# A change to a kernel

A Trainium2 kernel in raw Bass. Each change is traced through the code before it is run; then its result is given, and at the end why.

## The inputs

From the reference program:

~~~python
kernel_name = 'mk_gps_d1_gnn_r8_e12f5e'
~~~

The reference program's inputs, by name, type and shape:

~~~text
x: float32 [1250, 512]
src: int32 [41250]
dst: int32 [41250]
L0_gnn_W_self: float32 [512, 512]
L0_gnn_W_neigh: float32 [512, 512]
L0_gnn_b: float32 [512]
L0_mix_W_qkv: float32 [1536, 512]
L0_mix_b_qkv: float32 [1536]
L0_mix_W_out: float32 [512, 512]
L0_mix_b_out: float32 [512]
L0_ffn_router_w1: float32 [128, 512]
L0_ffn_router_b1: float32 [128]
L0_ffn_router_w2: float32 [8, 128]
L0_ffn_router_b2: float32 [8]
L0_ffn_norm_s_w: float32 [512]
L0_ffn_norm_s_b: float32 [512]
L0_ffn_norm_t_w: float32 [512]
L0_ffn_norm_t_b: float32 [512]
L0_ffn_sp_in_w: float32 [4, 1536, 512]
L0_ffn_sp_in_b: float32 [4, 1536]
L0_ffn_sp_out_w: float32 [4, 512, 512]
L0_ffn_sp_out_b: float32 [4, 512]
L0_ffn_tq_w: float32 [4, 512, 512]
L0_ffn_tq_b: float32 [4, 512]
L0_ffn_tk_w: float32 [4, 512, 512]
L0_ffn_tk_b: float32 [4, 512]
L0_ffn_tv_w: float32 [4, 512, 512]
L0_ffn_tv_b: float32 [4, 512]
L0_ffn_tp_w: float32 [4, 512, 512]
L0_ffn_tp_b: float32 [4, 512]
L0_ffn_cross_in_w: float32 [1536, 512]
L0_ffn_cross_in_b: float32 [1536]
L0_ffn_cross_out_w: float32 [512, 512]
L0_ffn_cross_out_b: float32 [512]
L0_ffn_norm_mlp_w: float32 [512]
L0_ffn_norm_mlp_b: float32 [512]
L0_ffn_mlp_w1: float32 [2048, 512]
L0_ffn_mlp_b1: float32 [2048]
L0_ffn_mlp_w2: float32 [512, 2048]
L0_ffn_mlp_b2: float32 [512]
~~~

## The kernel

This version passes the check below. Parts that the changes do not touch are left out, as marked.

~~~python
import numpy as np
from contextlib import ExitStack
import concourse.bass as bass
from concourse import mybir
F32 = mybir.dt.float32
F32R = mybir.dt.float32r
F16 = mybir.dt.float16
BF16 = mybir.dt.bfloat16
I32 = mybir.dt.int32
ACT = mybir.ActivationFunctionType
ALU = mybir.AluOpType
AX = mybir.AxisListType
NODES, D, HEADS, EXPERTS = 1250, 512, 8, 4
HD = D // HEADS
SCALE = HD ** -0.5
TOK = 125
NT = NODES // TOK
FB = D // 128
NP = 418
TP = 3 * NP
# ... lines 21 to 23 left out
NCH = EDGES // (ET * CH)
EPC = ET * CH
WIN = 32
NW = 40
# ... lines 28 to 31 left out
EPS = 1e-5
MLPQ = 4
BLK = FB * 128
V_GNN, V_MIX, V_MIXO = 0, 4, 16
V_SW, V_SB, V_TW, V_TB = 20, 24, 28, 32
V_CIN, V_COUT, V_MW, V_MB, V_M1, V_M2, V_R1 = 36, 48, 52, 56, 60, 76, 80
NVEC = 81
def slots_of(lengths):
    out = []
# ... lines 41 to 47 stand in the diff
        if SLOTS[k - d] == SLOTS[k]:
            return d
    return None
def since_in_loop(base, length, passes, r):
# ... lines 52 to 58 stand in the diff
AGG_OF, AGG_BANK = [0, 2, 3, 4], [0, 0, 3, 0]
RING = 4
OUT_BANK = 4
T_BANK, T_BANKS = 5, 3
AHEAD = 3
def score_plan(causal):
    plan, at = [], 1
    for n in range(2 * NT):
# ... lines 67 to 80 left out
        at = (at + count) % RING
# ... lines 82 to 84 left out
    for bank, first, n in pieces:
# ... lines 86 to 90 left out
def build(nc, A, out):
    ctx = ExitStack()
    with ctx:
        def sem(name):
            return ctx.enter_context(nc.semaphore(name))
        place = {"end": -(-nc.sbuf_base // 64) * 64}
        def sb(name, shape, dt, pos=None):
            pos = place["end"] if pos is None else pos
            size = 2 if dt in (F16, BF16) else 4
            for s in shape[1:]:
                size *= s
            place["end"] = pos + -(-size // 64) * 64
            assert place["end"] <= nc.sbuf_usable_end, name
            return nc.alloc_sbuf_tensor_at(name, shape, dt, offset=pos)
        ident = sb("ident", [128, 128], F32)
        identb = sb("identb", [128, 128], BF16)
        causal_mask = sb("causal_mask", [TOK, 3 * TOK], BF16)
        vecs = sb("vecs", [128, NVEC], F32)
# ... lines 109 to 112 left out
        w_raw = sb("w_raw", [128, 3, BLK], F32)
        w_hi = sb("w_hi", [128, 3, BLK], F32R)
        w_lo = sb("w_lo", [128, 3, BLK], F32R)
        xa_at = place["end"]
        xa_hi = sb("xa_hi", [128, FB, TP], F32R)
        xa_lo = sb("xa_lo", [128, FB, TP], F32R)
        xb_at = place["end"]
        xb_hi = sb("xb_hi", [128, FB, TP], F32R)
        xb_lo = sb("xb_lo", [128, FB, TP], F32R)
        feat_at = place["end"]
        feat = sb("feat", [128, FB, TP], F32)
        work_at = place["end"]
        tok_a = sb("tok_a", [TOK, NT, D], F32, work_at)
# ... lines 126 to 163 left out
        tok_b = sb("tok_b", [TOK, NT, D], F32, tok_b_at)
# ... lines 165 to 171 left out
        mean_col = sb("mean_col", [TOK, 1], F32)
        pooled = sb("pooled", [128, FB], F32)
        route = sb("route", [1, 64], F32)
# ... lines 175 to 181 stand in the diff
        q_stack = sb("q_stack", [128, 2, TP], F32R, work_at)
        k_hi = sb("k_hi", [128, 2, TP], F32R)
        k_lo = sb("k_lo", [128, 2, TP], F32R)
        v_feat = sb("v_feat", [128, TP], F32)
        v_tok = sb("v_tok", [TOK, NT, 2, 128], F32R)
        probs = sb("probs", [TOK, PROBS, NODES], F32)
        pt_hi = sb("pt_hi", [TOK, PT, 4 * TOK], F32R)
# ... lines 189 to 194 stand in the diff
        d_xt = nc.dram_tensor("d_xt", [2, 128, FB, TP], F32, kind="Internal").ap()
        s_const = sem("s_const")
        s_constv = sem("s_constv")
# ... lines 198 to 201 left out
        s_w_raw = [sem(f"s_w_raw{i}") for i in range(3)]
        s_w_split = sem("s_w_split")
        s_w_hi = sem("s_w_hi")
        s_w_used = sem("s_w_used")
        s_tr = sem("s_tr")
# ... lines 207 to 211 left out
        s_tmp = sem("s_tmp")
# ... lines 213 to 236 left out
        s_mixout = sem("s_mixout")
        s_x1 = sem("s_x1")
        s_st = sem("s_st")
# ... lines 240 to 246 stand in the diff
        s_route = sem("s_route")
        s_route_act = sem("s_route_act")
        s_ld_ev = sem("s_ld_ev")
# ... lines 250 to 268 left out
        s_o_half = sem("s_o_half")
        s_o = sem("s_o")
        s_xc_hi = sem("s_xc_hi")
# ... lines 272 to 295 stand in the diff
        NBATCH = [2 * sum(g + 1 if c else 5 for g in range(5)) for _, _, c in ATT]
        DELAY = [1, 0, 1]
        DELAY_DVE = [0, 0, 0]
# ... lines 299 to 351 left out
        def _(sp):
# ... lines 353 to 357 left out
            def weights(k, slot, ago, source):
                if ago is not None:
                    sp.wait_ge(s_w_split, k - ago + 1)
                sp.dma_start(w_raw[:, slot, :], source).then_inc(s_w_raw[slot], 16)
            def block_of(name, index):
                return A[name][bass.ds(index, 1), :, :].rearrange("o p n -> (o p) n")
# ... lines 364 to 386 left out
            for a, (name, base, _) in enumerate(ATT):
# ... lines 388 to 399 left out
                if a == 0:
                    sp.wait_ge(s_tr_act, 24)
                    sp.wait_ge(s_tmp, 24)
                    sp.dma_start(d_xt[0], f32(xb_hi[:, :, :])).then_inc(s_xt_st, 16)
                    sp.dma_start(d_xt[1], f32(xb_lo[:, :, :])).then_inc(s_xt_st, 16)
# ... lines 405 to 408 left out
                for j in range(4):
                    k = base + 12 + j
                    weights(k, SLOTS[k], since(k), block_of("w_" + name, first + 12 + j))
                if a == 0:
                    sp.wait_ge(s_w_used, base + 12)
# ... lines 414 to 432 stand in the diff
            pool.memset(ident[:, :], 0.0).then_inc(s_const, 1)
            pool.wait_ge(s_const, 1)
            pool.affine_select(out=ident[:, :], in_=ident[:, :], compare_op=ALU.not_equal, fill=1.0, base=0,
# ... lines 436 to 444 left out
            def carry_wait(column=20):
                return pool.tensor_tensor(pool_tick[:, column:column + 1], pool_tick[:, 21:22], pool_tick[:, 22:23], ALU.add)
            pool.memset(pool_tick[:, :], 0.0).then_inc(s_const, 1)
            pool.wait_ge(s_const, 9)
            def split(k, slot, ago, count):
                pool.wait_ge(s_w_raw[slot], 16 * count)
                if ago is not None:
                    pool.wait_ge(s_w_used, k - ago + 1)
                carry_wait()
# ... lines 454 to 459 stand in the diff
            def split_at(k):
                split(k, SLOTS[k], since(k), nth(k))
            def split_loop(base, length, i, r):
                per_pass = sum(x % 3 == r % 3 for x in range(length))
                split(base + length * i + r, r % 3, since_in_loop(base, length, 4, r), nth(base + r) + per_pass * i)
# ... lines 465 to 471 left out
            pool.wait_ge(s_x1, NT)
            pool.memset(mean_col[:, :], 1.0 / NODES).then_inc(s_const, 1)
            pool.iota(expert_no_i[:, :], [[0, 2], [1, EXPERTS]], base=-100, channel_multiplier=0).then_inc(s_const, 1)
            for a, (_, base, causal) in enumerate(ATT):
# ... lines 476 to 478 left out
                def prob(n, i):
                    pool.wait_ge(s_recip, 20 * (4 * a + i) + n + 1)
                    carry_wait(n)
                    p = probs[:, n % PROBS, 0:plan[n][0]]
                    pool.tensor_scalar(p, p, stats[:, n % PROBS, 7:8], 1.0, ALU.mult, ALU.mult).then_inc(s_prob, 1)
                with pool.Fori(0, 3) as i:
                    for n in range(10):
                        prob(n, i)
                    for r in range(3):
                        split_loop(base, 3, i + 1, r)
                    for n in range(10, 20):
                        prob(n, i)
# ... lines 491 to 503 stand in the diff
            flat = lambda ap: ap.rearrange("p (a n) -> p a n", a=3)
            act.wait_ge(s_constv, 2)
            def ln_root(n):
                act.wait_ge(s_ln, 8 * n + 3)
                act.activation(ln_r[:, 1, :], ln_r[:, 0, :], ACT.Sqrt).then_inc(s_ln_sqrt, 1)
            def banks_to_feature(base, targets):
                m = base
                for t0, nt in TB:
                    for f in range(FB):
                        act.wait_ge(s_tr, m + 1)
                        for x, (dst, sc, bi) in enumerate(targets):
                            o = dst[:, f, t0 * TOK:(t0 + nt) * TOK]
                            src = ps[:, 6 + m % 2, 0:nt * TOK]
                            if sc is None:
                                ins = act.activation(o, src, ACT.Copy)
                            else:
                                ins = act.activation(o, src, ACT.Identity, scale=vecs[:, sc + f:sc + f + 1],
                                                     bias=vecs[:, bi + f:bi + f + 1])
                        ins.then_inc(s_tr_act, 1)
                        m += 1
            ln_root(0)
            banks_to_feature(0, [(xa_hi, None, None)])
            act.activation(small[:, 6:7], small[:, 5:6], ACT.Copy).then_inc(s_win_free, 2)
# ... lines 527 to 542 left out
            with act.Fori(0, 4) as i:
                def mix_in(dst, bank, r, s):
                    act.wait_ge(s_w_used, W_MIX + 3 * i + (r + 1))
                    act.activation(flat(dst[:, :]), wide(bank), ACT.Identity,
                                   bias=vecs[:, bass.ds(V_MIX + 4 * r + i, 1)]).then_inc(s, 1)
# ... lines 548 to 568 left out
            for a, (name, base, causal) in enumerate(ATT):
# ... lines 570 to 574 left out
                with act.Fori(0, 4) as i:
                    P = 4 * a + i
                    act.wait_ge(s_w_used, base + 3 * i + 1)
                    for h in range(2):
                        lo = 64 * h
                        act.activation(flat(k_hi[lo:lo + 64, h, :]), ps[lo:lo + 64, 0:3, 0:NP], ACT.Identity,
                                       bias=bias[lo:lo + 64, bass.ds(b0 + i, 1)]).then_inc(s_k_hi, 1)
                    act.wait_ge(s_w_used, base + 3 * i + 2)
                    for h in range(2):
                        lo = 64 * h
                        act.activation(flat(q_stack[lo:lo + 64, h, :]), ps[lo:lo + 64, 3:6, 0:NP], ACT.Identity,
                                       bias=bias[lo:lo + 64, bass.ds(b0 + 4 + i, 1)]).then_inc(s_q_hi, 1)
# ... lines 587 to 594 left out
                    def half_out(g):
# ... lines 596 to 600 left out
                        act.activation(o_half[64 * h:64 * h + 64, :], ps[64 * (1 - h):64 * (1 - h) + 64, OUT_BANK, 0:2 * TOK],
                                       ACT.Copy).then_inc(s_o_half, 1)
                    act.wait_ge(s_w_used, base + 3 * i + 3)
                    v_bias = bias[:, bass.ds(b0 + 8 + i, 1)]
                    act.activation(v_feat[:, 2 * NP:TP], ps[:, 0, 0:NP], ACT.Identity, bias=v_bias)
                    act.activation(v_feat[:, 0:2 * NP].rearrange("p (a n) -> p a n", a=2), ps[:, 6:8, 0:NP],
                                   ACT.Identity, bias=v_bias).then_inc(s_v, 1)
# ... lines 608 to 618 left out
                    for what, m, g, b in order_behind(a, DELAY[a]):
                        if what == "s":
                            exps(m)
                        if what == "t":
                            act.wait_ge(s_pt, BASE_B[a] + nb * i + (m + 1))
                            if m >= PT:
                                act.wait_ge(s_pv, BASE_B[a] + nb * i + (m - PT + 1))
                            act.activation(pt_hi[:, m % PT, :], ps[0:TOK, T_BANK + m % T_BANKS, 0:4 * TOK], ACT.Copy)\
# ... lines 627 to 634 stand in the diff
                        act.wait_ge(s_xt_st, 32)
                        act.wait_ge(s_w_used, base + 12 + j + 1)
                        act.activation(flat(xb_hi[:, j, :]), wide(3 * (j % 2)), ACT.Identity,
                                       bias=sp_vecs[:, 12 + j:13 + j]).then_inc(s_pj_a, 1)
# ... lines 639 to 663 stand in the diff
            flat = lambda ap: ap.rearrange("p (a n) -> p a n", a=3)
            dve.memset(f32(xa_hi[:, :, NODES:TP]), 0.0)
            dve.memset(f32(xa_lo[:, :, NODES:TP]), 0.0)
            dve.memset(small[:, :], 0.0).then_inc(s_constv, 1)
            dve.wait_ge(s_const, 2)
            dve.tensor_copy(identb[:, :], ident[:, :]).then_inc(s_constv, 1)
            def norm(n, src, dst):
                for t in range(NT):
                    ins = dve.bn_stats(ln_stats[:, t, :], src[:, t, :])
                ins.then_inc(s_ln, 1)
                dve.wait_ge(s_ln, 8 * n + 1)
                for t in range(NT):
                    ins = dve.bn_aggr(ln_mv[:, t, :], ln_stats[:, t, :])
                ins.then_inc(s_ln, 1)
                dve.wait_ge(s_ln, 8 * n + 2)
                v, r, q, h = (ln_r[:, x, :] for x in range(4))
                dve.tensor_scalar(v, ln_mv[:, :, 1], EPS, None, ALU.add).then_inc(s_ln, 1)
                dve.wait_ge(s_ln_sqrt, n + 1)
                dve.reciprocal(q, r).then_inc(s_ln, 1)
                dve.wait_ge(s_ln, 8 * n + 4)
                dve.tensor_tensor(h, q, q, ALU.mult).then_inc(s_ln, 1)
                dve.wait_ge(s_ln, 8 * n + 5)
                dve.tensor_tensor(h, h, v, ALU.mult).then_inc(s_ln, 1)
                dve.wait_ge(s_ln, 8 * n + 6)
                dve.tensor_scalar(h, h, -0.5, 1.5, ALU.mult, ALU.add).then_inc(s_ln, 1)
                dve.wait_ge(s_ln, 8 * n + 7)
                dve.tensor_tensor(r, q, h, ALU.mult).then_inc(s_ln, 1)
                dve.wait_ge(s_ln, 8 * n + 8)
                for t in range(NT):
                    dve.tensor_scalar(dst[:, t, :], src[:, t, :], ln_mv[:, t, 0:1], ln_r[:, 1, t:t + 1],
                                      ALU.subtract, ALU.mult).then_inc(s_ln_done, 1)
            def banks_to_feature(base, targets):
                m = base
                for t0, nt in TB:
                    for f in range(FB):
                        dve.wait_ge(s_tr_act, m - GAP[base] + 1)
                        span = slice(t0 * TOK, (t0 + nt) * TOK)
                        src = ps[:, 6 + m % 2, 0:nt * TOK]
                        if targets[0][2] is None:
# ... lines 703 to 709 stand in the diff
                                ins = dve.tensor_scalar(norm_tmp[:, x, 0:nt * TOK], src, vecs[:, sc + f:sc + f + 1],
                                                        vecs[:, bi + f:bi + f + 1], ALU.mult, ALU.add)
                            ins.then_inc(s_tr_dve, 1)
                            dve.wait_ge(s_tr_dve, m - GAP[base] + 1)
                            for x, (hi, lo, sc, bi) in enumerate(targets):
                                ins = dve.tensor_tensor(lo[:, f, span], norm_tmp[:, x, 0:nt * TOK], f32(hi[:, f, span]),
                                                        ALU.subtract)
                                ins.then_inc(s_tmp, 1)
                        m += 1
# ... lines 719 to 865 left out
            for a, (name, base, causal) in enumerate(ATT):
# ... lines 867 to 871 left out
                with dve.Fori(0, 4) as i:
# ... lines 873 to 924 left out
                    for what, m, g, b in order_behind(a, DELAY_DVE[a]):
# ... lines 926 to 928 left out
                        if what == "t":
# ... lines 930 to 936 left out
                            dve.tensor_tensor(pt_lo[:, m % PT, :], ps[0:TOK, T_BANK + m % T_BANKS, 0:4 * TOK],
                                              f32(pt_hi[:, m % PT, :]), ALU.subtract).then_inc(s_pt_lo, 1)
                        if what == "o":
# ... lines 940 to 945 stand in the diff
                        .then_inc(s_xc_lo, 1)
                for j in range(FB):
                    bank = wide(3 * (j % 2))
                    if name == "sp":
                        dve.wait_ge(s_pj_a, j + 1)
                        dve.scalar_tensor_tensor(flat(xb_lo[:, j, :]), bank, sp_vecs[:, 12 + j:13 + j],
                                                 flat(f32(xb_hi[:, j, :])), ALU.add, ALU.subtract).then_inc(s_pj_d, 1)
                    if name == "tp":
                        dve.wait_ge(s_w_used, base + 12 + j + 1)
                        if j:
                            dve.wait_ge(s_pj_d, 4 + 3 * j)
                        dve.scalar_tensor_tensor(flat(proj_tmp[:, :]), bank, tp_vecs[:, 12 + j:13 + j],
                                                 flat(f32(xa_hi[:, j, :])), ALU.add, ALU.add).then_inc(s_pj_d, 1)
                        dve.wait_ge(s_pj_d, 4 + 3 * j + 1)
                        dve.tensor_tensor(proj_tmp[:, :], proj_tmp[:, :], f32(xa_lo[:, j, :]), ALU.add).then_inc(s_pj_d, 1)
# ... lines 961 to 992 stand in the diff
                pe.wait_ge(s_w_split, k + 1)
                parts = ((w_hi, x_hi), (w_hi, x_lo), (w_lo, x_hi))
                for c in range(FB):
                    for n, (w, x) in enumerate(parts):
                        for p in range(3):
                            ins = pe.matmul(ps[:, (bank + p) % 8, 0:NP], w[:, slot, 128 * c:128 * c + 128],
                                            x[:, c, NP * p:NP * p + NP], start=(first and c == 0 and n == 0),
                                            stop=(last and c == FB - 1 and n == 2))
                ins.then_inc(s_w_used, 1)
            def to_feature(base, norm_no, src):
                m = base
                for t0, nt in TB:
                    pe.wait_ge(s_ln_done, NT * norm_no + t0 + nt)
                    for f in range(FB):
                        if m - base >= 2:
                            pe.wait_ge(s_tr_dve, TRD[base] + (m - base) - 1)
                        for t in range(nt):
                            ins = pe.transpose(ps[:, 6 + m % 2, t * TOK:(t + 1) * TOK],
                                               src[:, t0 + t, 128 * f:128 * f + 128], ident[0:TOK, 0:TOK])
                        ins.then_inc(s_tr, 1)
                        m += 1
            def to_nodes(base, readers, read_base):
                for t in range(NT):
                    if t >= 2:
                        pe.wait_ge(readers, read_base + t - 1)
                    for f in range(FB):
                        ins = pe.transpose(ps[0:TOK, 6 + t % 2, 128 * f:128 * f + 128],
                                           feat[:, f, t * TOK:(t + 1) * TOK], ident[:, :])
                    ins.then_inc(s_tr, 1)
# ... lines 1022 to 1136 left out
            for a, (name, base, causal) in enumerate(ATT):
# ... lines 1138 to 1147 left out
                with pe.Fori(0, 4) as i:
# ... lines 1149 to 1188 left out
                    for what, m, g, b in order(a):
# ... lines 1190 to 1202 left out
                        if what == "p":
                            pe.wait_ge(s_pt_lo, BASE_B[a] + nb * i + (m + 1))
                            if b == 0 and g >= 1:
                                pe.wait_ge(s_o, 10 * P + g)
                            for x in range(2):
                                kt = 2 * b + x
                                for part in (pt_hi, pt_lo):
                                    ins = pe.matmul(ps[:, OUT_BANK, 0:2 * TOK], v_tok[:, kt, g // 5, :],
                                                    part[:, m % PT, 2 * TOK * x:2 * TOK * (x + 1)],
                                                    start=(kt == 0 and part is pt_hi),
# ... lines 1213 to 1247 stand in the diff
    g = {k: np.asarray(v) for k, v in inputs.items()}
    def blocks(w):
        o, n = w.shape[-2:]
        w = w.reshape(-1, o // 128, 128, n // 512, 4, 128)
        return w.transpose(0, 1, 3, 5, 4, 2)
    def flat(b):
        return np.ascontiguousarray(b).reshape(-1, 128, BLK)
    def columns(v):
        return np.swapaxes(v.reshape(v.shape[:-1] + (-1, 128)), -1, -2)
    def kqv(w):
        q, k, v = np.split(w, 3, axis=-2)
        return np.concatenate([k, q, v], axis=-2)
    def kqv_b(v):
# ... lines 1261 to 1268 stand in the diff
        "x": np.ascontiguousarray(g["x"]),
        "src": np.ascontiguousarray(g["src"]),
        "dst": np.ascontiguousarray(g["dst"]),
        "w_gnn": flat(np.stack([blocks(g["L0_gnn_W_self"])[0, :, 0], blocks(g["L0_gnn_W_neigh"])[0, :, 0]], axis=1)),
# ... lines 1273 to 1280 stand in the diff
            g[p + "norm_mlp_w"], g[p + "norm_mlp_b"], g[p + "mlp_b1"], g[p + "mlp_b2"], g[p + "router_b1"])], axis=1)),
        "v_sp": np.ascontiguousarray(np.concatenate([columns(kqv_b(g[p + "sp_in_b"])), columns(g[p + "sp_out_b"])], axis=2)),
        "v_tp": np.ascontiguousarray(np.concatenate([columns(g[p + n]) for n in ("tk_b", "tq_b", "tv_b", "tp_b")], axis=2)),
# ... lines 1284 to 1294 left out
~~~

## The check

Each version is built for the chip and then run in the instruction-level simulator with its race detector on. The run must end, and the outputs must be finite and agree with the reference within bounds. A version can fail by a data race, a semaphore race, a deadlock, NaN or inf, wrong values, a read of memory that it has not written, or a refusal by the build. The simulator fills memory that was never written with NaN and refuses most reads of bytes that still belong to an earlier tile.

## Change 1, to the kernel above

~~~diff
--- before.py
+++ after.py
@@ -41,7 +41,7 @@
     for n in lengths:
         out += [r % 3 for r in range(n)]
     return out
-STRETCH = [8] + [3] * 4 + [4] + ([3] * 4 + [4]) * 3 + [8] * 4
+STRETCH = [8] + [3] * 4 + [4] + ([3] * 4 + [4]) * 3
 SLOTS = slots_of(STRETCH)
 def since(k):
     for d in range(1, k + 1):
@@ -52,7 +52,11 @@
     return min(since(base + length * i + r) for i in range(passes))
 W_GNN, W_MIX, W_MIXO = 0, 8, 20
 W_SP, W_TP, W_CR, W_MLP = 24, 40, 56, 72
-assert len(SLOTS) == W_MLP + 32
+assert len(SLOTS) == W_MLP
+MLP_ORDER = [("up", 0), ("up", 1), ("down", 0), ("up", 2), ("down", 1), ("up", 3), ("down", 2), ("down", 3)]
+MLP_BLOCKS = [(kind, i, r) for kind, i in MLP_ORDER for r in range(4)]
+def block_no(kind, i, r):
+    return MLP_BLOCKS.index((kind, i, r))
 PROBS, PT = 5, 4
 ROUTE_STEPS = 10
 EDGE_KEYS, EDGE_INSIDE, EDGE_BOUNDS, EDGE_DONE = 9, 21, 25, 28
@@ -175,7 +179,6 @@
         expert_no = sb("expert_no", [1, 2 * EXPERTS], F32)
         expert_no_i = sb("expert_no_i", [1, 2 * EXPERTS], I32)
         route_i = sb("route_i", [1, 2], I32)
-        mlp_tmp = sb("mlp_tmp", [128, 2, TP], F32)
         xc_hi = sb("xc_hi", [128, FB, TP], F32R, work_at)
         xc_lo = sb("xc_lo", [128, FB, TP], F32R)
         proj_tmp = sb("proj_tmp", [128, TP], F32)
@@ -189,6 +192,31 @@
         pt_lo = sb("pt_lo", [TOK, PT, 4 * TOK], F32R)
         o_half = sb("o_half", [128, 2 * TOK], F32)
         stats = sb("stats", [TOK, PROBS, 8], F32)
+        oc_hi = sb("oc_hi", [128, FB, TP], F32R, xa_at)
+        oc_lo = sb("oc_lo", [128, FB, TP], F32R)
+        wout_hi = sb("wout_hi", [128, FB, D], F32R, xb_at)
+        wout_lo = sb("wout_lo", [128, FB, D], F32R)
+        tok_z = sb("tok_z", [TOK, NT, D], F32)
+        bias_out = sb("bias_out", [TOK, D], F32)
+        assert place["end"] <= feat_at
+        h2_hi = sb("h2_hi", [128, FB, TP], F32R, work_at)
+        h2_lo = sb("h2_lo", [128, FB, TP], F32R)
+        down_hi = sb("down_hi", [128, FB, D], F32R)
+        down_lo = sb("down_lo", [128, FB, D], F32R)
+        bend = sb("bend", [128, 4, 4 * TOK], F32)
+        x1_back = sb("x1_back", [TOK, 4, D], F32)
+        bias_down = sb("bias_down", [TOK, D], F32)
+        mlp_tmp = sb("mlp_tmp", [128, 2, TP], F32)
+        end_stats = sb("end_stats", [TOK, NT, 6], F32)
+        end_mv = sb("end_mv", [TOK, NT, 2], F32)
+        end_r = sb("end_r", [TOK, 4, NT], F32)
+        last_hi = sb("last_hi", [128, FB, D], F32R, work_at)
+        last_lo = sb("last_lo", [128, FB, D], F32R)
+        tok_x = sb("tok_x", [TOK, NT, D], F32, feat_at)
+        assert place["end"] <= work_at + 4 * FB * TP
+        hid_hi = [sb(f"hid_hi{x}", [128, FB, TP], F32R, at) for x, at in ((0, xa_at), (1, xb_at))]
+        hid_lo = [sb(f"hid_lo{x}", [128, FB, TP], F32R, at + 4 * FB * TP) for x, at in ((0, xa_at), (1, xb_at))]
+        down_w = lambda i: (down_hi, down_lo) if i < 3 else (last_hi, last_lo)
         ps = ctx.enter_context(nc.psum_tensor("ps", [128, 8, 512], F32))
         d_x1 = nc.dram_tensor("d_x1", [TOK, NT, D], F32, kind="Internal").ap()
         d_xn = nc.dram_tensor("d_xn", [TOK, NT, D], F32, kind="Internal").ap()
@@ -240,7 +268,6 @@
         s_st_xn = sem("s_st_xn")
         s_x_again = sem("s_x_again")
         s_xn_back = sem("s_xn_back")
-        s_x1_back = sem("s_x1_back")
         s_xt_st = sem("s_xt_st")
         s_xt_ld = sem("s_xt_ld")
         s_pool_mm = sem("s_pool_mm")
@@ -272,24 +299,37 @@
         s_xc_lo = sem("s_xc_lo")
         s_pj_a = sem("s_pj_a")
         s_pj_d = sem("s_pj_d")
-        s_zero = sem("s_zero")
-        s_b2 = sem("s_b2")
+        s_oc_hi = sem("s_oc_hi")
+        s_oc_lo = sem("s_oc_lo")
+        s_ld_bias = sem("s_ld_bias")
+        s_resid = sem("s_resid")
+        s_proj = sem("s_proj")
+        s_sum = sem("s_sum")
+        s_end = sem("s_end")
+        s_end_sqrt = sem("s_end_sqrt")
+        s_z = sem("s_z")
+        s_z_tr = sem("s_z_tr")
+        s_bend = sem("s_bend")
+        s_h2_hi = sem("s_h2_hi")
+        s_h2 = sem("s_h2")
+        s_x1_back = [sem(f"s_x1_back{x}") for x in range(2)]
+        s_base = sem("s_base")
+        s_m_raw = [sem(f"s_m_raw{x}") for x in range(3)]
+        s_m_hi = sem("s_m_hi")
+        s_m_split = sem("s_m_split")
+        s_up = sem("s_up")
+        s_down = sem("s_down")
         s_gelu = sem("s_gelu")
         s_hid_hi = sem("s_hid_hi")
         s_hid = sem("s_hid")
         s_acc = sem("s_acc")
-        s_sum2 = sem("s_sum2")
-        s_final = sem("s_final")
         s_out = sem("s_out")
         f32 = lambda ap: ap.bitcast(F32)
         TR1 = 12
         TR2 = TR1 + NT
         TR3 = TR2 + 12
-        TR4 = TR3 + NT
-        TR5 = TR4 + 12
-        TR6 = TR5 + NT
-        GAP = {0: 0, TR2: NT, TR4: 2 * NT}
-        TRD = {0: 0, TR2: 12, TR4: 24}
+        GAP = {0: 0, TR2: NT}
+        TRD = {0: 0, TR2: 12}
         TB = [(0, 4), (4, 4), (8, 2)]
         ATT = [
             ("sp", W_SP, False), ("tp", W_TP, True), ("cr", W_CR, False)]
@@ -414,19 +454,36 @@
                     sp.wait_ge(s_xt_st, 32)
                     sp.dma_start(f32(xa_hi[:, :, :]), d_xt[0]).then_inc(s_xt_ld, 16)
                     sp.dma_start(f32(xa_lo[:, :, :]), d_xt[1]).then_inc(s_xt_ld, 16)
-            sp.wait_ge(s_w_used, W_MLP)
+            sp.wait_ge(s_w_used, W_CR + 12)
             sp.wait_ge(s_st_xn, 16)
-            sp.dma_start(tok_b[:, :, :], d_xn).then_inc(s_xn_back, 16)
-            with sp.Fori(0, MLPQ) as i:
-                for r in range(8):
-                    weights(W_MLP + 8 * i + r, r % 3, since_in_loop(W_MLP, 8, 4, r), block_of("w_mlp", 8 * i + r))
-            sp.wait_ge(s_tr, TR5)
+            sp.dma_start(tok_z[:, :, :], d_xn).then_inc(s_xn_back, 16)
+            sp.dma_start(bias_out[:, :], A["bias_out"]).then_inc(s_ld_bias, 16)
+            def mlp_weights(n):
+                if n < 3:
+                    sp.wait_ge(s_w_split, W_CR + 16)
+                else:
+                    sp.wait_ge(s_m_split, n - 2)
+                sp.dma_start(w_raw[:, n % 3, :], block_of("w_mlp", n)).then_inc(s_m_raw[n % 3], 16)
+            for n in range(3):
+                mlp_weights(n)
+            sp.wait_ge(s_oc_lo, 3)
             sp.wait_ge(s_st, 16)
-            sp.dma_start(tok_b[:, :, :], d_x1).then_inc(s_x1_back, 16)
+            sp.dma_start(bias_down[:, :], A["bias_down"]).then_inc(s_ld_bias, 16)
+            for x in range(2):
+                sp.dma_start(x1_back[:, 2 * x:2 * x + 2, :], d_x1[:, 2 * x:2 * x + 2, :]).then_inc(s_x1_back[x], 16)
+            for n in range(3, 8):
+                mlp_weights(n)
+                if n < 6:
+                    x = n - 1
+                    sp.wait_ge(s_base, 4 * (x - 1))
+                    sp.dma_start(x1_back[:, x % 2 * 2:x % 2 * 2 + 2, :], d_x1[:, 2 * x:2 * x + 2, :])\
+                        .then_inc(s_x1_back[x % 2], 16)
+            for n in range(8, len(MLP_BLOCKS)):
+                mlp_weights(n)
             out_dram = out.rearrange("(t p) d -> p t d", p=TOK)
             for t in range(0, NT, 2):
-                sp.wait_ge(s_final, t + 2)
-                sp.dma_start(out_dram[:, t:t + 2, :], tok_b[:, t:t + 2, :]).then_inc(s_out, 16)
+                sp.wait_ge(s_acc, 3 * NT + t + 2)
+                sp.dma_start(out_dram[:, t:t + 2, :], tok_x[:, t:t + 2, :]).then_inc(s_out, 16)
             sp.wait_ge(s_out, 16 * NT // 2)
         @block.gpsimd
         def _(pool):
@@ -454,6 +511,15 @@
                 pool.tensor_copy(w_hi[:, slot, :], w_raw[:, slot, :]).then_inc(s_w_hi, 1)
                 pool.wait_ge(s_w_hi, k + 1)
                 pool.tensor_tensor(w_lo[:, slot, :], w_raw[:, slot, :], f32(w_hi[:, slot, :]), ALU.subtract)\
+                    .then_inc(s_w_split, 1)
+            def split_out(j):
+                k = W_CR + 12 + j
+                pool.wait_ge(s_w_raw[SLOTS[k]], 16 * nth(k))
+                pool.wait_ge(s_w_used, W_CR + 12)
+                carry_wait()
+                pool.tensor_copy(wout_hi[:, j, :], w_raw[:, SLOTS[k], :]).then_inc(s_w_hi, 1)
+                pool.wait_ge(s_w_hi, k + 1)
+                pool.tensor_tensor(wout_lo[:, j, :], w_raw[:, SLOTS[k], :], f32(wout_hi[:, j, :]), ALU.subtract)\
                     .then_inc(s_w_split, 1)
             def nth(k):
                 return SLOTS[:k + 1].count(SLOTS[k])
@@ -491,13 +557,50 @@
                 for n in range(10):
                     prob(n, 3)
                 for j in range(3):
-                    split_at(base + 12 + j)
+                    split_out(j) if a == 2 else split_at(base + 12 + j)
                 for n in range(10, 20):
                     prob(n, 3)
-                split_at(base + 15)
-            with pool.Fori(0, MLPQ) as i:
-                for r in range(8):
-                    split_loop(W_MLP, 8, i, r)
+                split_out(3) if a == 2 else split_at(base + 15)
+            pool.wait_ge(s_xn_back, 16)
+            pool.wait_ge(s_ld_bias, 16)
+            for t in range(NT):
+                pool.tensor_tensor(tok_z[:, t, :], tok_z[:, t, :], bias_out[:, :], ALU.add).then_inc(s_resid, 1)
+            def split_mlp(n):
+                kind, i, r = MLP_BLOCKS[n]
+                pool.wait_ge(s_m_raw[n % 3], 16 * (n // 3 + 1))
+                if kind == "up":
+                    q = 4 * i + r
+                    hi, lo = w_hi[:, q % 3, :], w_lo[:, q % 3, :]
+                    if q >= 3:
+                        pool.wait_ge(s_up, q - 2)
+                else:
+                    hi, lo = (w[:, r, :] for w in down_w(i))
+                    if r == 0 and i in (1, 2):
+                        pool.wait_ge(s_down, NT * i)
+                    if r == 0 and i == 3:
+                        pool.wait_ge(s_up, 16)
+                pool.tensor_copy(hi, w_raw[:, n % 3, :]).then_inc(s_m_hi, 1)
+                pool.wait_ge(s_m_hi, n + 1)
+                pool.tensor_tensor(lo, w_raw[:, n % 3, :], f32(hi), ALU.subtract).then_inc(s_m_split, 1)
+            for n in range(3):
+                split_mlp(n)
+            for m in range(12):
+                t0, nt = TB[m // FB]
+                span = slice(t0 * TOK, (t0 + nt) * TOK)
+                pool.wait_ge(s_bend, m + 1)
+                pool.tensor_copy(h2_hi[:, m % FB, span], bend[:, m % 4, 0:nt * TOK]).then_inc(s_h2_hi, 1)
+            pool.wait_ge(s_ld_bias, 32)
+            for n in range(3, 8):
+                split_mlp(n)
+                for t in (2 * n - 6, 2 * n - 5):
+                    x = t // 2
+                    pool.wait_ge(s_x1_back[x % 2], 16 * (x // 2 + 1))
+                    pool.wait_ge(s_z, t + 1)
+                    pool.tensor_tensor(tok_x[:, t, :], tok_x[:, t, :], x1_back[:, t % 4, :], ALU.add).then_inc(s_base, 1)
+                    pool.wait_ge(s_base, 2 * t + 1)
+                    pool.tensor_tensor(tok_x[:, t, :], tok_x[:, t, :], bias_down[:, :], ALU.add).then_inc(s_base, 1)
+            for n in range(8, len(MLP_BLOCKS)):
+                split_mlp(n)
         @block.scalar
         def _(act):
             wide = lambda b: ps[:, b:b + 3, 0:NP]
@@ -627,8 +730,13 @@
                                 .then_inc(s_pt_hi, 1)
                         if what == "o":
                             half_out(g)
+                act.wait_ge(s_o, 40 * (a + 1))
+                if name == "cr":
+                    for p in range(3):
+                        act.activation(oc_hi[:, :, NP * p:NP * p + NP], feat[:, :, NP * p:NP * p + NP], ACT.Copy)\
+                            .then_inc(s_oc_hi, 1)
+                    continue
                 for j in range(FB):
-                    act.wait_ge(s_o, 40 * (a + 1))
                     act.activation(xc_hi[:, j, :], feat[:, j, :], ACT.Copy).then_inc(s_xc_hi, 1)
                 for j in range(FB):
                     if name == "sp":
@@ -639,25 +747,32 @@
                     elif name == "tp":
                         act.wait_ge(s_pj_d, 4 + 3 * j + 2)
                         act.activation(xa_hi[:, j, :], proj_tmp[:, :], ACT.Copy).then_inc(s_pj_a, 1)
-                    else:
-                        act.wait_ge(s_w_used, base + 12 + j + 1)
-                        act.wait_ge(s_xc_lo, 4 * (a + 1))
-                        act.activation(flat(feat[:, j, :]), wide(3 * (j % 2)), ACT.Identity,
-                                       bias=vecs[:, V_COUT + j:V_COUT + j + 1]).then_inc(s_pj_a, 1)
-            ln_root(3)
-            banks_to_feature(TR4, [(xa_hi, V_MW, V_MB)])
-            act.wait_ge(s_zero, 1)
-            for j in range(FB):
-                act.activation(feat[:, j, :], feat[:, j, :], ACT.Identity, bias=vecs[:, V_M2 + j:V_M2 + j + 1])\
-                    .then_inc(s_b2, 1)
-            with act.Fori(0, MLPQ) as i:
-                for r in range(4):
-                    act.wait_ge(s_w_used, W_MLP + 8 * i + (r + 1))
-                    if r >= 2:
-                        act.wait_ge(s_hid, 4 * i + (r - 1))
-                    act.activation(flat(mlp_tmp[:, r % 2, :]), wide(3 * (r % 2)), ACT.Gelu,
-                                   bias=vecs[:, bass.ds(V_M1 + 4 * i + r, 1)]).then_inc(s_gelu, 1)
-                act.wait_ge(s_hid, 4 * i + 4)
+            def root(b):
+                t0, nt = TB[b]
+                act.wait_ge(s_end, 8 * b + 3)
+                act.activation(end_r[:, 1, t0:t0 + nt], end_r[:, 0, t0:t0 + nt], ACT.Sqrt).then_inc(s_end_sqrt, 1)
+            def bends(b):
+                nt = TB[b][1]
+                for f in range(FB):
+                    m = FB * b + f
+                    act.wait_ge(s_z_tr, m + 1)
+                    if m >= 4:
+                        act.wait_ge(s_h2, m - 3)
+                    act.activation(bend[:, m % 4, 0:nt * TOK], ps[:, 4 + m % 2, 0:nt * TOK], ACT.Identity,
+                                   scale=vecs[:, V_MW + f:V_MW + f + 1], bias=vecs[:, V_MB + f:V_MB + f + 1])\
+                        .then_inc(s_bend, 1)
+            root(0)
+            root(1)
+            bends(0)
+            root(2)
+            bends(1)
+            bends(2)
+            for q in range(4 * MLPQ):
+                act.wait_ge(s_up, q + 1)
+                if q >= 2:
+                    act.wait_ge(s_hid, q - 1)
+                act.activation(flat(mlp_tmp[:, q % 2, :]), wide(3 * (q % 2)), ACT.Gelu,
+                               bias=vecs[:, V_M1 + q:V_M1 + q + 1]).then_inc(s_gelu, 1)
         @block.vector
         def _(dve):
             wide = lambda b: ps[:, b:b + 3, 0:NP]
@@ -703,7 +818,7 @@
                             hi, lo = targets[0][:2]
                             dve.tensor_tensor(lo[:, f, span], src, f32(hi[:, f, span]), ALU.subtract).then_inc(s_tr_dve, 1)
                         else:
-                            written = {TR2: 0, TR4: 24}[base] + len(targets) * (m - base)
+                            written = len(targets) * (m - base)
                             if written:
                                 dve.wait_ge(s_tmp, written)
                             for x, (hi, lo, sc, bi) in enumerate(targets):
@@ -940,6 +1055,13 @@
                             out_tiles(g)
                     while late:
                         recip(late.pop(0)[0])
+                if name == "cr":
+                    for p in range(3):
+                        dve.wait_ge(s_oc_hi, p + 1)
+                        cols = slice(NP * p, NP * p + NP)
+                        dve.tensor_tensor(oc_lo[:, :, cols], feat[:, :, cols], f32(oc_hi[:, :, cols]), ALU.subtract)\
+                            .then_inc(s_oc_lo, 1)
+                    continue
                 for j in range(FB):
                     dve.wait_ge(s_xc_hi, 4 * a + j + 1)
                     dve.tensor_tensor(xc_lo[:, j, :], feat[:, j, :], f32(xc_hi[:, j, :]), ALU.subtract)\
@@ -961,32 +1083,83 @@
                         dve.wait_ge(s_pj_a, 4 + j + 1)
                         dve.tensor_tensor(xa_lo[:, j, :], proj_tmp[:, :], f32(xa_hi[:, j, :]), ALU.subtract)\
                             .then_inc(s_pj_d, 1)
-            dve.wait_ge(s_xn_back, 16)
-            for t in range(NT):
-                dve.wait_ge(s_tr, TR3 + t + 1)
-                dve.tensor_tensor(tok_a[:, t, :], ps[0:TOK, 6 + t % 2, :], tok_b[:, t, :], ALU.add).then_inc(s_x1, 1)
-            dve.memset(feat[:, :, :], 0.0).then_inc(s_zero, 1)
-            dve.wait_ge(s_x1, 2 * NT)
-            norm(3, tok_a, tok_b)
-            banks_to_feature(TR4, [(xa_hi, xa_lo, V_MW, V_MB)])
-            dve.wait_ge(s_b2, FB)
-            with dve.Fori(0, MLPQ) as i:
-                for r in range(4):
-                    dve.wait_ge(s_gelu, 4 * i + (r + 1))
-                    dve.tensor_copy(xb_hi[:, r, :], mlp_tmp[:, r % 2, :]).then_inc(s_hid_hi, 1)
-                    dve.wait_ge(s_hid_hi, 4 * i + (r + 1))
-                    dve.tensor_tensor(xb_lo[:, r, :], mlp_tmp[:, r % 2, :], f32(xb_hi[:, r, :]), ALU.subtract)\
-                        .then_inc(s_hid, 1)
-                for r in range(4):
-                    dve.wait_ge(s_w_used, W_MLP + 8 * i + (4 + r + 1))
-                    f = flat(feat[:, r, :])
-                    dve.tensor_tensor(f, wide(3 * (r % 2)), f, ALU.add).then_inc(s_acc, 1)
-            dve.wait_ge(s_x1_back, 16)
-            for t in range(NT):
-                dve.wait_ge(s_tr, TR5 + t + 1)
-                dve.tensor_tensor(tok_a[:, t, :], ps[0:TOK, 6 + t % 2, :], tok_a[:, t, :], ALU.add).then_inc(s_sum2, 1)
-                dve.wait_ge(s_sum2, t + 1)
-                dve.tensor_tensor(tok_b[:, t, :], tok_a[:, t, :], tok_b[:, t, :], ALU.add).then_inc(s_final, 1)
+            dve.memset(f32(h2_hi[:, :, NODES:TP]), 0.0)
+            dve.memset(f32(h2_lo[:, :, NODES:TP]), 0.0)
+            def summed(t):
+                dve.wait_ge(s_proj, t + 1)
+                dve.wait_ge(s_resid, t + 1)
+                dve.tensor_tensor(tok_x[:, t, :], ps[0:TOK, 6 + t % 2, :], tok_z[:, t, :], ALU.add).then_inc(s_sum, 1)
+                dve.wait_ge(s_sum, t + 1)
+                ins = dve.bn_stats(end_stats[:, t, :], tok_x[:, t, :])
+                if t + 1 in [t0 + nt for t0, nt in TB]:
+                    ins.then_inc(s_end, 1)
+            def spread(b):
+                t0, nt = TB[b]
+                dve.wait_ge(s_end, 8 * b + 1)
+                for t in range(t0, t0 + nt):
+                    ins = dve.bn_aggr(end_mv[:, t, :], end_stats[:, t, :])
+                ins.then_inc(s_end, 1)
+                dve.wait_ge(s_end, 8 * b + 2)
+                dve.tensor_scalar(end_r[:, 0, t0:t0 + nt], end_mv[:, t0:t0 + nt, 1], EPS, None, ALU.add).then_inc(s_end, 1)
+            def scaled(b):
+                t0, nt = TB[b]
+                v, r, q, h = (end_r[:, x, t0:t0 + nt] for x in range(4))
+                dve.wait_ge(s_end_sqrt, b + 1)
+                dve.reciprocal(q, r).then_inc(s_end, 1)
+                dve.wait_ge(s_end, 8 * b + 4)
+                dve.tensor_tensor(h, q, q, ALU.mult).then_inc(s_end, 1)
+                dve.wait_ge(s_end, 8 * b + 5)
+                dve.tensor_tensor(h, h, v, ALU.mult).then_inc(s_end, 1)
+                dve.wait_ge(s_end, 8 * b + 6)
+                dve.tensor_scalar(h, h, -0.5, 1.5, ALU.mult, ALU.add).then_inc(s_end, 1)
+                dve.wait_ge(s_end, 8 * b + 7)
+                dve.tensor_tensor(r, q, h, ALU.mult).then_inc(s_end, 1)
+                dve.wait_ge(s_end, 8 * b + 8)
+                for t in range(t0, t0 + nt):
+                    dve.tensor_scalar(tok_z[:, t, :], tok_x[:, t, :], end_mv[:, t, 0:1], end_r[:, 1, t:t + 1],
+                                      ALU.subtract, ALU.mult).then_inc(s_z, 1)
+            def rest(b):
+                t0, nt = TB[b]
+                span = slice(t0 * TOK, (t0 + nt) * TOK)
+                for f in range(FB):
+                    m = FB * b + f
+                    dve.wait_ge(s_h2_hi, m + 1)
+                    dve.tensor_tensor(h2_lo[:, f, span], bend[:, m % 4, 0:nt * TOK], f32(h2_hi[:, f, span]), ALU.subtract)\
+                        .then_inc(s_h2, 1)
+            for t in range(4):
+                summed(t)
+            spread(0)
+            summed(4)
+            scaled(0)
+            for t in range(5, 8):
+                summed(t)
+            spread(1)
+            summed(8)
+            scaled(1)
+            summed(9)
+            spread(2)
+            rest(0)
+            scaled(2)
+            rest(1)
+            rest(2)
+            for kind, i in MLP_ORDER:
+                if kind == "up":
+                    for r in range(4):
+                        q = 4 * i + r
+                        if r == 0 and i >= 2:
+                            dve.wait_ge(s_down, NT * (i - 1))
+                        dve.wait_ge(s_gelu, q + 1)
+                        dve.tensor_copy(hid_hi[i % 2][:, r, :], mlp_tmp[:, q % 2, :]).then_inc(s_hid_hi, 1)
+                        dve.wait_ge(s_hid_hi, q + 1)
+                        dve.tensor_tensor(hid_lo[i % 2][:, r, :], mlp_tmp[:, q % 2, :], f32(hid_hi[i % 2][:, r, :]),
+                                          ALU.subtract).then_inc(s_hid, 1)
+                else:
+                    for t in range(NT):
+                        dve.wait_ge(s_down, NT * i + t + 1)
+                        if i == 0:
+                            dve.wait_ge(s_base, 2 * t + 2)
+                        dve.tensor_tensor(tok_x[:, t, :], ps[0:TOK, 6 + t % 2, :], tok_x[:, t, :], ALU.add)\
+                            .then_inc(s_acc, 1)
         @block.tensor
         def _(pe):
             def linear(k, slot, x_hi, x_lo, bank, first=True, last=True):
@@ -1213,35 +1386,86 @@
                                                     stop=(kt == kts - 1 and part is pt_lo))
                             ins.then_inc(s_pv, 1)
                     pe.wait_ge(s_o, 10 * P + 10)
+                if name == "cr":
+                    break
                 pe.wait_ge(s_xc_lo, 4 * (a + 1))
                 for j in range(FB):
                     if j >= 2:
                         if name == "sp":
                             pe.wait_ge(s_pj_d, j - 1)
-                        elif name == "tp":
+                        else:
                             pe.wait_ge(s_pj_d, 4 + 3 * (j - 2) + 1)
+                    linear(base + 12 + j, SLOTS[base + 12 + j], xc_hi, xc_lo, 3 * (j % 2))
+            def rows_by(bank, x_hi, x_lo, t, hi, lo):
+                for c in range(FB):
+                    for n, (x, w) in enumerate(((x_hi, hi), (x_hi, lo), (x_lo, hi))):
+                        ins = pe.matmul(ps[0:TOK, bank, :], x[:, c, t * TOK:(t + 1) * TOK], w[:, c, :],
+                                        start=(c == 0 and n == 0), stop=(c == FB - 1 and n == 2))
+                return ins
+            def proj(t):
+                if t in (0, 3, 6):
+                    pe.wait_ge(s_oc_lo, t // 3 + 1)
+                if t >= 2:
+                    pe.wait_ge(s_sum, t - 1)
+                rows_by(6 + t % 2, oc_hi, oc_lo, t, wout_hi, wout_lo).then_inc(s_proj, 1)
+            def turn(b):
+                t0, nt = TB[b]
+                pe.wait_ge(s_z, t0 + nt)
+                for f in range(FB):
+                    m = FB * b + f
+                    if m >= 2:
+                        pe.wait_ge(s_bend, m - 1)
+                    for t in range(nt):
+                        ins = pe.transpose(ps[:, 4 + m % 2, t * TOK:(t + 1) * TOK], tok_z[:, t0 + t, 128 * f:128 * f + 128],
+                                           ident[0:TOK, 0:TOK])
+                    ins.then_inc(s_z_tr, 1)
+            def up(q, p):
+                for c in range(FB):
+                    for n, (w, x) in enumerate(((w_hi, h2_hi), (w_hi, h2_lo), (w_lo, h2_hi))):
+                        ins = pe.matmul(ps[:, 3 * (q % 2) + p, 0:NP], w[:, q % 3, 128 * c:128 * c + 128],
+                                        x[:, c, NP * p:NP * p + NP], start=(c == 0 and n == 0),
+                                        stop=(c == FB - 1 and n == 2))
+                return ins
+            pe.wait_ge(s_w_split, W_CR + 16)
+            for t in range(7):
+                proj(t)
+            turn(0)
+            for t in range(7, NT):
+                proj(t)
+            turn(1)
+            pe.wait_ge(s_m_split, 2)
+            pe.wait_ge(s_h2, 4)
+            up(0, 0)
+            up(1, 0)
+            turn(2)
+            pe.wait_ge(s_h2, 8)
+            up(0, 1)
+            pe.wait_ge(s_bend, 12)
+            up(1, 1)
+            pe.wait_ge(s_h2, 12)
+            up(0, 2).then_inc(s_up, 1)
+            up(1, 2).then_inc(s_up, 1)
+            for kind, i in MLP_ORDER:
+                if kind == "up":
+                    for r in range(4):
+                        q = 4 * i + r
+                        if q < 2:
+                            continue
+                        pe.wait_ge(s_m_split, block_no(kind, i, r) + 1)
+                        pe.wait_ge(s_gelu, q - 1)
+                        for p in range(3):
+                            ins = up(q, p)
+                        ins.then_inc(s_up, 1)
+                else:
+                    pe.wait_ge(s_m_split, block_no(kind, i, 3) + 1)
+                    pe.wait_ge(s_hid, 4 * i + 4)
+                    for t in range(NT):
+                        u = NT * i + t
+                        if u >= 2:
+                            pe.wait_ge(s_acc, u - 1)
                         else:
-                            pe.wait_ge(s_pj_a, 8 + j - 1)
-                    linear(base + 12 + j, SLOTS[base + 12 + j], xc_hi, xc_lo, 3 * (j % 2))
-            pe.wait_ge(s_pj_a, 12)
-            to_nodes(TR3, s_x1, NT)
-            to_feature(TR4, 3, tok_b)
-            pe.wait_ge(s_tmp, 36)
-            with pe.Fori(0, MLPQ) as i:
-                for r in range(4):
-                    if r >= 2:
-                        pe.wait_ge(s_gelu, 4 * i + (r - 1))
-                    linear(W_MLP + 8 * i + r, r % 3, xa_hi, xa_lo, 3 * (r % 2))
-                for r in range(4):
-                    if r < 2:
-                        pe.wait_ge(s_gelu, 4 * i + (r + 3))
-                    else:
-                        pe.wait_ge(s_acc, 4 * i + (r - 1))
-                    if r == 0:
-                        pe.wait_ge(s_hid, 4 * i + 4)
-                    linear(W_MLP + 8 * i + 4 + r, (4 + r) % 3, xb_hi, xb_lo, 3 * (r % 2))
-                pe.wait_ge(s_acc, 4 * i + 4)
-            to_nodes(TR5, s_sum2, 0)
+                            pe.wait_ge(s_sum, NT)
+                        rows_by(6 + t % 2, hid_hi[i % 2], hid_lo[i % 2], t, *down_w(i)).then_inc(s_down, 1)
 def kernel(**inputs):
     import concourse.bacc as bacc
     from concourse.bass_utils import run_bass_kernel_spmd
@@ -1261,8 +1485,10 @@
         q, k, w = np.split(v, 3, axis=-1)
         return np.concatenate([k, q, w], axis=-1)
     p = "L0_ffn_"
-    w1 = blocks(g[p + "mlp_w1"])[0, :, 0].reshape(MLPQ, 4, 128, 4, 128)
-    w2 = blocks(g[p + "mlp_w2"])[0].transpose(1, 0, 2, 3, 4)
+    w1 = blocks(g[p + "mlp_w1"])[0, :, 0].reshape(4 * MLPQ, 128, BLK)
+    w2 = g[p + "mlp_w2"].T.reshape(4 * MLPQ, 128, D)
+    w_mlp = np.stack([(w1 if kind == "up" else w2)[4 * i + r] for kind, i, r in MLP_BLOCKS])
+    across = lambda v: np.ascontiguousarray(np.broadcast_to(v, (TOK, D)))
     experts = lambda qkv, o: np.ascontiguousarray(np.concatenate([qkv, o], axis=1)).reshape(-1, 128, BLK)
     e4 = lambda w: blocks(w).reshape(EXPERTS, -1, 128, BLK)
     arrays = {
@@ -1273,8 +1499,10 @@
         "w_mix": flat(blocks(np.concatenate([kqv(g["L0_mix_W_qkv"]), g["L0_mix_W_out"]]))),
         "w_sp": experts(e4(kqv(g[p + "sp_in_w"])), e4(g[p + "sp_out_w"])),
         "w_tp": experts(e4(np.concatenate([g[p + "tk_w"], g[p + "tq_w"], g[p + "tv_w"]], axis=1)), e4(g[p + "tp_w"])),
-        "w_cr": flat(blocks(np.concatenate([kqv(g[p + "cross_in_w"]), g[p + "cross_out_w"]]))),
-        "w_mlp": flat(np.concatenate([w1, w2], axis=1)),
+        "w_cr": np.concatenate([flat(blocks(kqv(g[p + "cross_in_w"]))), g[p + "cross_out_w"].T.reshape(FB, 128, D)]),
+        "w_mlp": w_mlp,
+        "bias_out": across(g[p + "cross_out_b"]),
+        "bias_down": across(g[p + "mlp_b2"]),
         "vecs": np.ascontiguousarray(np.concatenate([columns(v) for v in (
             g["L0_gnn_b"], kqv_b(g["L0_mix_b_qkv"]), g["L0_mix_b_out"], g[p + "norm_s_w"], g[p + "norm_s_b"],
             g[p + "norm_t_w"], g[p + "norm_t_b"], kqv_b(g[p + "cross_in_b"]), g[p + "cross_out_b"],
~~~

### Trace

1. Diff hunks, in order.
- STRETCH, W_MLP assert, MLP_ORDER: the MLP leaves SLOTS and gets 32 blocks of its own.
- SBUF: `mlp_tmp` moves. New at `xa_at`: `oc_*`. At `xb_at`: `wout_*`, `tok_z`, `bias_out`. At `work_at`: `h2_*`, `down_*`, `bend`, `x1_back`, `bias_down`, `mlp_tmp`, `end_*`, and again `last_*`. At `feat_at`: `tok_x`. `hid_*` lie over xa and xb.
- Semaphores: the tail set is replaced; TR4 to TR6 go.
- SP: loads of `tok_z`, the biases, `x1_back` and MLP weights; output from `tok_x`.
- Pool: `split_out`, residual bias, `split_mlp`, `h2_hi` copies, base additions.
- ACT: `oc_hi`, `root`, `bends`, Gelu.
- DVE: `oc_lo`, `summed`, `spread`, `scaled`, `rest`, hidden splits, accumulation.
- PE: `rows_by`, `proj` (banks 6, 7), `turn` (4, 5), `up` (0-2, 3-5), down (6, 7).
- Host: weights re-laid, broadcast biases.

2. MLP weight ring. `up` 0 is n=0..3, `up` 1 is 4..7, `down` 0 is 8..11. Block n uses w_raw slot n%3, and SP waits `s_m_split >= n - 2`, which means block n-3 is split. For n<3 it waits `s_w_split >= 72`, so the last projection split is finished. Pool waits `16 * (n // 3 + 1)` on the slot's own semaphore, and the next DMA on that slot cannot start before the split. This holds for n=3, 8 and 31.

3. Can SP and Pool lock each other around `x1_back`? After issuing n=3, SP waits `s_base >= 4`. Pool splits 3 and adds t=0,1, which gives 4. SP then loads x=2 and issues n=4, Pool reaches 8, and SP loads x=3. After n=5, 12 comes from t=4,5, which need only x=2. The n=3 split needs `s_up >= 1`, and PE reaches it without `s_base`. No cycle.

4. xa and xb regions. TP = 1254, so a [128,4,1254] fp32 tensor is 20064 bytes, padded to 20096. `oc_*` fill xa exactly. xb takes 8192+8192+20480+2048 = 38912 of 40192. `split_out` and the `tok_z` load wait for `s_w_used >= 68`, after the cross K/Q/V products. `hid_lo` starts at +20064, just where the 20064 bytes of `hid_hi` stop. These fit.

5. The work region. h2_hi 20096, h2_lo to 40192, down_* to 56576, bend to 64576, x1_back to 72768, bias_down to 74816, mlp_tmp to 84864, small ones to about 85440. The old layout there runs q_stack 10048, k_hi, k_lo, v_feat, v_tok, probs, pt_hi, pt_lo to 86464, so no space fault arises here.

6. The feat region. `feat` occupies feat_at to feat_at+20064, and `work_at = place["end"]` is feat_at+20096. `tok_x` is [125,10,512] fp32, 20480 bytes per partition. Question: does it overhang? Yes, by 20480-20096 = 384 bytes, 96 words past `work_at`. The overhanging words are tok_x[:,9,416:512]. They share bytes with h2_hi[0:125,0,0:96], since `h2_hi` is placed at `work_at`. The assert `place["end"] <= work_at + 4 * FB * TP` accepts this: it limits the overhang to the first 20064 bytes of the work area instead of forbidding it. It also overlaps last_hi[:,0,0:96].

7. Are the two uses apart in time? DVE writes the words in `summed(9)`: `dve.tensor_tensor(tok_x[:, t, :], ps[0:TOK, 6 + t % 2, :], tok_z[:, t, :], ALU.add)`, after `s_proj >= 10` and `s_resid >= 10`. Pool writes them at m=0: `pool.tensor_copy(h2_hi[:, m % FB, span], bend[...])` with f=0 and columns 0 to 499, after `s_bend >= 1`.

8. Is Pool's write ordered after `summed(9)`? `s_bend` 1 comes from `bends(0)`, after `root(1)`, which waits `s_end >= 11`. That is the third increment of `spread(1)`. DVE then issues `summed(8)`, `scaled(1)`, `summed(9)`. Nothing makes bend 0 wait for the last of these. The split blocks Pool ran before, n=0..2, do not wait on `s_sum` either.

9. Is `summed(9)` ordered after Pool's write? PE's proj(9) follows `turn(0)`, whose m=3 waits `s_bend >= 2`. That proves ACT wrote bends 0 and 1, not that Pool copied either. proj(9) itself waits `s_sum >= 8`. DVE first waits for `s_h2_hi` in `rest(0)`, after `summed(9)`. So neither direction is ordered: two engines write the same 384 bytes on 125 partitions with no chain between them.

10. The overlap continues. `scaled(2)` reads tok_x[:,9,:] after `rest(0)` has waited for `s_h2_hi >= 4`, so whichever writer came last decides its data. If Pool wrote last, token row 9 is normalised from h2 values; if DVE did, `rest(0)` and PE use sums as h2_hi. Later, in the n=7 round, Pool does `pool.tensor_tensor(tok_x[:, t, :], ...)` for t=9. PE's `up(q, p)` with p=0 reads h2_hi[:,0,0:418] for later q, e.g. q=6 or 7, while Pool waits only on `s_x1_back`, `s_z` and `s_base`. That is a second unordered pair, and it changes h2_hi for the later hidden blocks. Values would be wrong on any schedule.

11. Feat reuse otherwise. tok_x[:,0] is written after DVE's `oc_lo` passes, each of which waited `s_oc_hi` up to 3, so ACT's reads of `feat` are complete.

12. PE banks. proj(2) reads tokens to 375, inside `oc` piece 0 (418); proj(5) to 750, inside 836; t=6 waits for 3. `up(0,0)` uses bank 0 and `up(1,0)` bank 3, while `turn(2)` uses 4 and 5. `up(1,1)` takes bank 4 after `s_bend >= 12`, and `up(1,2)` bank 5 follows it. Down banks 6 and 7 wait `s_sum >= 10` for the first two, then `s_acc >= u - 1`. No collision. One row group is 512 fp32, one 2 KiB bank, which the Trainium skill's PSUM page gives as the limit.

13. `last_*` written for i=3 waits `s_up >= 16`, so h2 reads are over. But last_hi[:,0,0:96] also shares bytes with tok_x[:,9,416:512], which DVE accumulates into until the end. Pool's copy does not wait for `s_acc` of `down` 1 or 2 there. A third conflict from the same overhang.

14. Weighing. The 384-byte overlap is certain from the printed sizes, and the earliest clash is the unordered pair of steps 7 to 9, met before any output exists. Wrong values would follow anyway, but only at the comparison after the run. With the race detector on, a data race is the forecast first failure.

Verdict before the run: it fails with a data race (chance of passing: 3 in 100).

### Result

The version failed with a semaphore race.

~~~text
SemaphoreRace: SP (I-583) increments semaphore 182:s_ld_bias from 16 to 32 and is not ordered after Pool (I-1567)'s wait for it >= 16, which can be met by SP (I-574) (incremented it to 16) and also by this update: on hardware the wait may pass after either.
~~~

## Trying a fix

SP (I-583), the `bias_down` load, raises `s_ld_bias` from 16 to 32. Pool (I-1567) waits for 16, raised by SP (I-574), the `bias_out` load. SP issues the second load after `s_oc_lo` 3 and `s_st`; neither proves that Pool passed its wait or that the first load landed. The change put both on one semaphore; a second one separates the counts wherever Pool stands. Two more faults are printed. Step 6's 384-byte overhang needs `h2_hi` and `last_hi` moved behind `tok_x`. And `turn(0)`, issued before `proj(7)`, waits `s_bend` 1 at m=2; ACT runs `root(1)` first, waiting `s_end` 11, which needs `summed(7)` and so `proj(7)`: a deadlock. Moving `proj(7)` ahead opens it.

~~~diff
--- before.py
+++ after.py
@@ -200,5 +200,7 @@
         bias_out = sb("bias_out", [TOK, D], F32)
         assert place["end"] <= feat_at
-        h2_hi = sb("h2_hi", [128, FB, TP], F32R, work_at)
+        tok_x = sb("tok_x", [TOK, NT, D], F32, feat_at)
+        end_at = place["end"]
+        h2_hi = sb("h2_hi", [128, FB, TP], F32R, end_at)
         h2_lo = sb("h2_lo", [128, FB, TP], F32R)
         down_hi = sb("down_hi", [128, FB, D], F32R)
@@ -211,7 +213,6 @@
         end_mv = sb("end_mv", [TOK, NT, 2], F32)
         end_r = sb("end_r", [TOK, 4, NT], F32)
-        last_hi = sb("last_hi", [128, FB, D], F32R, work_at)
+        last_hi = sb("last_hi", [128, FB, D], F32R, end_at)
         last_lo = sb("last_lo", [128, FB, D], F32R)
-        tok_x = sb("tok_x", [TOK, NT, D], F32, feat_at)
         assert place["end"] <= work_at + 4 * FB * TP
         hid_hi = [sb(f"hid_hi{x}", [128, FB, TP], F32R, at) for x, at in ((0, xa_at), (1, xb_at))]
@@ -303,4 +304,5 @@
         s_oc_lo = sem("s_oc_lo")
         s_ld_bias = sem("s_ld_bias")
+        s_ld_down = sem("s_ld_down")
         s_resid = sem("s_resid")
         s_proj = sem("s_proj")
@@ -469,5 +471,5 @@
             sp.wait_ge(s_oc_lo, 3)
             sp.wait_ge(s_st, 16)
-            sp.dma_start(bias_down[:, :], A["bias_down"]).then_inc(s_ld_bias, 16)
+            sp.dma_start(bias_down[:, :], A["bias_down"]).then_inc(s_ld_down, 16)
             for x in range(2):
                 sp.dma_start(x1_back[:, 2 * x:2 * x + 2, :], d_x1[:, 2 * x:2 * x + 2, :]).then_inc(s_x1_back[x], 16)
@@ -590,5 +592,5 @@
                 pool.wait_ge(s_bend, m + 1)
                 pool.tensor_copy(h2_hi[:, m % FB, span], bend[:, m % 4, 0:nt * TOK]).then_inc(s_h2_hi, 1)
-            pool.wait_ge(s_ld_bias, 32)
+            pool.wait_ge(s_ld_down, 16)
             for n in range(3, 8):
                 split_mlp(n)
@@ -1428,8 +1430,8 @@
                 return ins
             pe.wait_ge(s_w_split, W_CR + 16)
-            for t in range(7):
+            for t in range(8):
                 proj(t)
             turn(0)
-            for t in range(7, NT):
+            for t in range(8, NT):
                 proj(t)
             turn(1)
~~~

Each bias semaphore now counts one load, so no later increment can meet Pool's wait. The shifted work area ends near 85824 bytes, below the old layout's end, and `last_*` still fit inside `h2_hi`. `proj(7)` needs only `s_sum` 6, which `root(0)` and `scaled(0)` allow, so `root(1)` and `turn(0)` can both finish. One semaphore is added. The remaining risk is a conflict with left-out lines or a further unordered reuse in the large new tail. Chance of passing: 77 in 100.

The patched version failed with a data race.

~~~text
RaceCondition: Single-core race (core 0)
WRITE(tok_x_133) without proper synchronization with prior op READ(feat_64) which is DVE instruction #2845, but this WRITE is only synchronized with DVE instructions through #2844.
Prior Instruction I-6194 : DVE TensorTensor wait:S[s_oc_hi]>=2 out=[dt.float32r@oc_lo_128_set+418:[[5016, 128], [1254, 4], [1, 418]]] in=[dt.float32@feat_64_set+418:[[5016, 128], [1254, 4], [1, 418]], dt.float32@oc_hi_127_set+418:[[5016, 128], [1254, 4], [1, 418]]] op=AluOpType.subtract  update:S[s_oc_lo]++1
Current Instruction I-6201 : DVE TensorTensor wait:S[s_resid]>=1 out=[dt.float32@tok_x_133_set:[[5120, 125], [1, 512]]] in=[dt.float32@ps_set+3072:[[4096, 125], [1, 512]], dt.float32@tok_z_131_set:[[5120, 125], [1, 512]]] op=AluOpType.add  update:S[s_sum]++1
~~~

### A second try, on top of the first

The semaphore race is gone, so the first cause was right; a data race that it hid now shows. I-6201 is DVE's `summed(0)`, writing `tok_x` over the bytes of `feat`. I-6194 is the `oc_lo` subtraction for p=1, reading `feat`. `summed(0)` waits `s_proj` 1, and `proj(0)` waited only `s_oc_lo` 1, so DVE is proved finished through #2844 and not #2845. Step 11 looked at ACT's reads of `feat` and left out DVE's own, and queue order alone does not order this write behind them. The change's `feat_at` placement brought it about. The third pass, which reads to the last column, is open too, so DVE must wait for `s_oc_lo` 3 once, before the tail's first writes; delaying `proj(0)` would bind PE needlessly.

~~~diff
--- before.py
+++ after.py
@@ -1086,4 +1086,5 @@
                         dve.tensor_tensor(xa_lo[:, j, :], proj_tmp[:, :], f32(xa_hi[:, j, :]), ALU.subtract)\
                             .then_inc(s_pj_d, 1)
+            dve.wait_ge(s_oc_lo, 3)
             dve.memset(f32(h2_hi[:, :, NODES:TP]), 0.0)
             dve.memset(f32(h2_lo[:, :, NODES:TP]), 0.0)
~~~

The three increments come from DVE instructions ahead of the wait, each needing only `s_oc_hi`, so the wait ends and covers every read of `feat`. It also covers DVE's own passes over `oc_hi` and `oc_lo` ahead of their later reuse by `hid_*`. The other same-engine reuses printed in the tail already wait on their own counts or on a chain through other engines, among them `s_sum`, `s_end`, `s_base`, `s_acc` by way of `s_down`. What remains is a hazard with left-out lines, or wrong values in the re-laid weights. Chance of passing: 82 in 100.

The patched version passed the check.

The pass confirms the two counts for the bias loads and DVE's wait for `s_oc_lo` 3; the patched version was not run on a chip. It is a cure and keeps the new tail. The pad memsets and `summed(0)` now follow the third `oc_lo` pass, though `summed(0)` shares bytes with the first two. No run showed the overhang or deadlock, or tested those hunks alone. "waited only `s_oc_lo` 1" omits PE's `s_w_split` wait, which proves nothing of DVE's `oc_lo` passes.

## Why change 1 failed

When DMAs increment one semaphore, an increment that a wait did not count is safe only after that wait, or after the increments that it counted. Both runs' messages bear this out: the pair went once each load had its own count. Before the change no such load existed; both biases came from `vecs`.

The shared count could also give wrong values on a chip. The Trainium skill's DMA page says that two in-flight DMAs on one semaphore can satisfy a wait before the first has landed. By its rule for HWDGE, 125 partitions allow at most k = 5, so each load posts at least 11 at once; two give 22 before any data lands. Pool could then add stale `bias_out` bytes. This needs the first load still in flight when the second is issued, which nothing printed excludes; not run.

The second fault's rule comes from its message: for the race detector, a DVE write over bytes that an earlier DVE compute instruction read needs a count, direct or through a chain, that proves that read finished, or an explicit drain. No run shows what a chip would do there. Before the change the tail's first sums went to `tok_a`, and DVE cleared `feat` only behind PE's `to_nodes(TR3, ...)`, which followed the projection.

The trace in hindsight. No step visited `s_ld_bias`. Steps 2 and 3 tested `s_m_raw` and `x1_back` correctly; listing SP's waits between the two bias loads would have shown that none follows Pool's wait. Step 14 took the overlap as the first failure without checking every semaphore that has two DMA increments.

Step 11 settled ACT's reads of `feat` and took DVE's own passes as finished because they stand earlier in the code. The count that reached `summed(0)` through `proj(0)` was 1 of 3.

Step 3 looked for a cycle only between SP and Pool, and step 9 used `turn(0)` without asking whether it could end. By recount it could not: its m=2 needs bend 0, ACT's `root(1)` stands before that bend, and `root(1)` needs `summed(7)`, whose product PE issued after `turn(0)`. So step 3's statement that PE reaches `s_up` 1 is false for the unpatched version. No message shows this; the two printed messages report races.

The overlap of steps 6 to 10 stands by recount: 20480 - 20096 = 384 bytes, with no order between `summed(9)` and Pool's first `h2_hi` copy. No message names it. The patched version lacks it, since `end_at = place["end"]` follows `tok_x` and `last_hi` moves with it.

Step 8 misnames one detail: `s_end` reaches 11 on the second increment that `spread(1)` makes, because the first of that batch of three comes from `summed(7)`. Its conclusion about the order is unaffected.

To carry over. When a change makes several DMAs increment one semaphore, check for each lower threshold that the next DMA is issued only after the consumer's wait has passed, or after the increments which that wait counts; waits on other engines' progress in between do not supply that order unless that progress itself follows one of the two. When a new tensor reuses bytes, look also for a count that covers the writing engine's own last reads of them.
